# A change to a kernel

A Trainium2 kernel in raw Bass. Each change is traced through the code before it is run; then its result is given, and at the end why.

## The inputs

From the reference program:

~~~python
kernel_name = 'mk_flamingo_gated_d1_seqx_r8_a0ae12'
~~~

The reference program's inputs, by name, type and shape:

~~~text
x: float32 [16, 64, 256]
ctx_2048: float32 [16, 64, 256]
g_xattn: float32 [1]
g_ffn: float32 [1]
L0_xattn_Wq: float32 [64, 64]
L0_xattn_bq: float32 [64]
L0_xattn_Wk: float32 [64, 64]
L0_xattn_bk: float32 [64]
L0_xattn_Wv: float32 [64, 64]
L0_xattn_bv: float32 [64]
L0_xattn_Wo: float32 [64, 64]
L0_xattn_bo: float32 [64]
L0_ffn_w_gating: float32 [2, 256, 1024]
L0_ffn_w_linear: float32 [1024, 256]
~~~

## The kernel

This version passes the check below. Parts that the changes do not touch are left out, as marked.

~~~python
from contextlib import ExitStack
import numpy as np
import concourse.bass as bass
from concourse import mybir
ALU = mybir.AluOpType
ACT = mybir.ActivationFunctionType
AX = mybir.AxisListType
F32 = mybir.dt.float32
BF16 = mybir.dt.bfloat16
I32 = mybir.dt.int32
I16 = mybir.dt.int16
B, CH, T = 16, 64, 256
H, D = 8, 8
HID = 1024
P = 128
TILES = B // 2
UNITS = 2 * H
KC = T // P
EPS = 1e-5
SCORE_SCALE = 1.0 / float(np.sqrt(np.float32(D)))
Q_TERMS = (0, 0, 0, 1, 1, 2)
K_TERMS = (0, 1, 2, 0, 1, 0)
TERMS = len(Q_TERMS)
MAX_ROW = 64
F_CH = HID // P
DIRECT_AT, OUT_AT, TURN_AT, ROTATED_AT, V_AT = 3, 7, 10, 11, 14
PAIRS = F_CH // 2
ROWS = TILES * P
HALF = ROWS // 2
HEAD_ORDER = (0, 2, 4, 6, 1, 3, 5, 7)
E4M3_MAGIC = 1.5 * 2.0 ** 20
E4M3_MIN_NORMAL = 2.0 ** -6
F32_EXPONENT = 0x7F800000
BF16_EXPONENT = 0x7F80
TWO_BF16_ONES = 1.0 + 0x3F80 / 2.0 ** 23
E4M3_MAGIC_BF16 = 1.5 * 2.0 ** 4
def rope_tables():
    theta = (1.0 / np.float32(10000.0) ** (np.arange(0, D // 2, 2, dtype=np.float32) / np.float32(D // 2)))
    angle = np.arange(T, dtype=np.float32)[None, :] * theta.astype(np.float32)[:, None]
    cos, sin = np.ones((D, T), np.float32), np.zeros((D, T), np.float32)
    for d in range(D // 2):
        cos[d] = np.cos(angle[d % 2])
        sin[d] = np.sin(angle[d % 2]) * (-1.0 if d < 2 else 1.0)
    return np.tile(cos, (P // D, 1)), np.tile(sin, (P // D, 1))
def rope_partner():
    d = np.arange(CH) % D
    return np.arange(CH) - d + np.where(d < D // 2, (d + 2) % 4, d)
def flamingo_layer(nc, x, ctx, g_xattn, g_ffn, w_heads, b_heads, wo_bv, w_gating, w_linear, cos_sin, ident, ones, out):
# ... lines 49 to 51 left out
    parts_dram = nc.dram_tensor("parts_dram", (2, 2, P, TERMS, T), BF16, kind="Internal").ap()
    with ExitStack() as stack:
        def sb(name, shape, dt):
            return stack.enter_context(nc.sbuf_tensor(name, shape, dt))
        def sem(name):
            return stack.enter_context(nc.semaphore(name))
# ... lines 58 to 102 left out
        xn_t = sb("xn_t", [P, 2, KC, HALF], BF16)
# ... lines 104 to 106 left out
        w_gate8 = sb("w_gate8", [P, KC * HID], BF16)
        w_up8 = sb("w_up8", [P, KC * HID], BF16)
        w_down8 = sb("w_down8", [P, F_CH * T], BF16)
        gelu_b, up_b = [ctx_sb[:, n * ROWS:(n + 1) * ROWS].bitcast(BF16).rearrange("p (m r) -> p m r", m=2)
                        for n in range(2)]
        act_b = sb("act_b", [P, 2, 2 * HALF], BF16)
        act_pow = sb("act_pow", [P, 2, 2 * HALF], BF16)
        act_sum = sb("act_sum", [P, 2, 2 * HALF], BF16)
        act8 = (q_exp[0], k_exp[0])
        ffn_b = xn_sb[:, 0:TILES * T // 2].bitcast(BF16)
        def bank(name):
            return stack.enter_context(nc.psum_tensor(name, [P, 512], F32))
        exp_ps = [bank(f"exp_ps{n}") for n in range(2)]
        max_ps = [bank(f"max_ps{n}") for n in range(2)]
        pv_ps = [bank(f"pv_ps{n}") for n in range(2)]
        misc_a = bank("misc_a")
        misc_b = bank("misc_b")
        ffn_ps = (max_ps, exp_ps)
        turned_max = [bank[0:2 * UNITS, 0:P // 2].bitcast(BF16) for bank in (misc_b, misc_a)]
        down_banks = (*pv_ps, misc_a, misc_b)
        def pair(buffer, slot):
            return buffer[:, slot]
        def turned_rows(bank):
            return bank[:].bitcast(BF16).rearrange("p (c r) -> p c r", c=KC)
        x_early = sem("x_early")
        x_loaded = sem("x_loaded")
        w_loaded = sem("w_loaded")
        consts_loaded = sem("consts_loaded")
        g_loaded = sem("g_loaded")
        ones_loaded = sem("ones_loaded")
# ... lines 137 to 139 left out
        wts_ready = sem("wts_ready")
# ... lines 141 to 166 left out
        maxrow_ready = sem("maxrow_ready")
# ... lines 168 to 183 left out
        xt_ready = sem("xt_ready")
        up_done = sem("up_done")
        gelu_ready = sem("gelu_ready")
        act_ready = sem("act_ready")
        act8_ready = sem("act8_ready")
        last_act8_ready = sem("last_act8_ready")
        down_done = sem("down_done")
# ... lines 191 to 193 left out
        EARLY = 2
        W_DMAS = 5
        CONST_DMAS = 5
        PARTS_STORED = 6 * 16
        EXPANDED = 3 * 16
        NEWTON_STEPS = 3
        LN_STEPS = 6 + 4 * NEWTON_STEPS
        def wait(eng, s, count):
            if isinstance(count, int) and count <= 0:
                return
            eng.wait_ge(s, count)
        def cols(i, n):
            return bass.ds(i * n, n)
        def run_steps(eng, step):
            def one(k, known):
                step(k, known % 2, *(0 <= known + ahead < TILES for ahead in (3, 2, 1, 0, -1)))
            for k in range(-3, 1):
                one(k, k)
            with eng.Fori(1, TILES - 4, 2) as k:
                one(k, 1)
                one(k + 1, 2)
            for k in range(TILES - 3, TILES):
                one(k, k)
        def is_step(k, *steps):
            return isinstance(k, int) and k in steps
        def rsqrt_start(eng, s, count, moments, norm):
            value, half, y, _ = norm
            eng.tensor_scalar(value, moments, EPS, None, ALU.add).then_inc(s, 1)
            eng.tensor_scalar(half, moments, EPS, -0.5, ALU.add, ALU.mult).then_inc(s, 1)
            eng.wait_ge(s, count + 1)
            eng.tensor_scalar(y.bitcast(I32), value.bitcast(I32), 1, None, ALU.logical_shift_right).then_inc(s, 1)
            eng.wait_ge(s, count + 3)
            eng.tensor_scalar(y.bitcast(I32), y.bitcast(I32), -1.0, float(0x5F3759DF), ALU.mult, ALU.add).then_inc(s, 1)
        def rsqrt_newton(eng, s, count, norm):
            _, half, y, work = norm
            eng.wait_ge(s, count)
            if y.shape[1] == 1:
                eng.scalar_tensor_tensor(work, y, y, half, ALU.mult, ALU.mult).then_inc(s, 1)
                eng.wait_ge(s, count + 1)
            else:
                eng.tensor_tensor(work, y, y, ALU.mult).then_inc(s, 1)
                eng.wait_ge(s, count + 1)
                count += 1
                eng.tensor_tensor(work, work, half, ALU.mult).then_inc(s, 1)
                eng.wait_ge(s, count + 1)
            eng.scalar_tensor_tensor(y, work, 1.5, y, ALU.add, ALU.mult).then_inc(s, 1)
        def round_hidden(eng, m, ready):
            eng.wait_ge(act_ready, 4 * m + 4)
            at = m % PAIRS * 2 * HALF
            eng.tensor_tensor(act8[m // PAIRS][:, at:at + 2 * HALF], act_sum[:, m % 2], act_pow[:, m % 2],
                              ALU.subtract).then_inc(ready, 1)
        def store(eng, s, b):
            eng.dma_start(out_tiles[s][:, 2 * b:2 * b + 2, :], x_sb[64 * s:64 * s + 64, 2 * b * T:(2 * b + 2) * T]
                          .rearrange("c (i t) -> c i t", t=T)).then_inc(out_stored, 16)
        block = stack.enter_context(nc.Block())
        @block.sync
        def _(sp):
            def load_tiles(dst, src, first, last, loaded):
                for s in range(2):
                    sp.dma_start(dst[64 * s:64 * s + 64, first * T:last * T].rearrange("c (i t) -> c i t", t=T),
                                 src[s][:, first:last, :]).then_inc(loaded, 16)
# ... lines 255 to 263 left out
            def fetch_ctx(i, p):
                wait(sp, v_done, i - 1)
                for s in range(2):
                    src = ctx_tiles[s][:, bass.ds(i, 1), :].rearrange("c i t -> c (i t)")
                    sp.dma_start(ctx_v[p][64 * s:64 * s + 64, :], src).then_inc(ctx_v_loaded[p], 16)
            def max_trip(i, p, s):
                sp.wait_ge(maxrow_ready, 2 * i + s + 1)
                sp.dma_start(q_exp[p][MAX_ROW:MAX_ROW + 2, s * H * T:(s + 1) * H * T],
                             max_rows[:, s]).then_inc(max_loaded[s], 16)
            def send_out(i, p):
                part_sems = (part0_ready, part1_ready, part2_ready)
                for part, (first, count) in enumerate(((0, 3), (3, 2), (5, 1))):
                    sp.wait_ge(part_sems[part], i + 1)
                    src = parts[:, part:part + 1, 0:T].broadcast_to((P, count, T))
                    sp.dma_start(parts_dram[p, 0][:, first:first + count, :], src).then_inc(parts_stored, 16)
                for first, count in ((0, 3), (3, 2), (5, 1)):
                    sp.dma_start(parts_dram[p, 1][:, first:first + count, :],
                                 parts[:, 0:count, T:2 * T]).then_inc(parts_stored, 16)
# ... lines 282 to 292 left out
            def step(k, par, project, split, maxima, exps, finish):
                if maxima:
                    bring_in(k + 1, 1 - par, 1)
                if exps:
                    max_trip(k, par, 1)
                if split:
                    if is_step(k, -2):
                        sp.wait_ge(zeroed_v, 3)
                        sp.wait_ge(zeroed_p, 3)
                        for p in range(2):
                            sp.dma_start(k_exp[p][MAX_ROW:MAX_ROW + 2, :].bitcast(F32), ones).then_inc(ones_loaded, 16)
                    fetch_ctx(k + 2, par)
                    send_out(k + 2, par)
                    bring_in(k + 2, par, 0)
                if maxima:
                    max_trip(k + 1, 1 - par, 0)
# ... lines 309 to 315 left out
        def _(pool):
# ... lines 317 to 320 left out
            def load_weights(n):
                if n < 2:
                    src = w_gating[n].rearrange("(c p) f -> p c f", p=P)
                    stage = w_stage[n][:].rearrange("p (c f) -> p c f", c=KC)
                else:
                    src = w_linear.rearrange("(f p) t -> p f t", p=P)
                    stage = w_stage[n][:].rearrange("p (f t) -> p f t", t=T)
                pool.dma_start(stage, src).then_inc(wts_loaded[n], 16)
            def half_of(t, c):
                return t[:, c * HID:(c + 1) * HID]
            def add_weights(n, c):
                pool.wait_ge(wts_pow, 2 * n + 2)
                wait(pool, wts_ready, 2 * n)
                nc.gpsimd.tensor_tensor(half_of(w_sum, c), half_of(w_stage[n], c), half_of(w_pow[n], c),
                                        ALU.add).then_inc(wts_sum, 1)
            def round_weights(n, c):
                pool.wait_ge(wts_sum, 2 * n + c + 1)
                nc.gpsimd.tensor_tensor(half_of((w_gate8, w_up8, w_down8)[n], c), half_of(w_sum, c),
                                        half_of(w_pow[n], c), ALU.subtract).then_inc(wts_ready, 1)
            def split_parts(i):
                pool.wait_ge(qk_ready, i + 1)
# ... lines 342 to 349 left out
            def of_both(t):
                return t.rearrange("p (n t) -> p n t", n=2)
            table = [rope_sb[:, n:n + 1, :].broadcast_to((P, 2, T)) for n in range(2)]
            def rotate_by_cos(i):
                pool.wait_ge(rope_done, 4 * i + 2)
                wait(pool, qk_ready, i)
                nc.gpsimd.tensor_tensor(of_both(by_cos[:]), of_both(rope_a[:]), table[0],
                                        ALU.mult).then_inc(cos_done, 1)
            def rotate_by_sin(i):
                pool.wait_ge(rope_done, 4 * i + 4)
                nc.gpsimd.tensor_tensor(of_both(by_sin[:]), of_both(rope_b[:]), table[1],
                                        ALU.mult).then_inc(sin_done, 1)
                wait(pool, left_ready, i)
                wait(pool, part0_ready, i)
                pool.wait_ge(cos_done, i + 1)
                pool.wait_ge(sin_done, i + 1)
                nc.gpsimd.tensor_tensor(qk[:], by_cos[:], by_sin[:], ALU.add).then_inc(qk_ready, 1)
            norm2_ap = [n[:] for n in norm2]
            def second_newton(i):
                _, half, y, work = norm2_ap
                for n in range(NEWTON_STEPS):
                    base = LN_STEPS * i + 6 + 4 * n
                    pool.wait_ge(ln2, base)
                    nc.gpsimd.tensor_tensor(work, y, y, ALU.mult).then_inc(ln2, 1)
                    pool.wait_ge(ln2, base + 1)
                    nc.gpsimd.tensor_tensor(work, work, half, ALU.mult).then_inc(ln2, 1)
                    pool.wait_ge(ln2, base + 2)
                    nc.gpsimd.tensor_tensor(work, work, one_and_half[:], ALU.add).then_inc(ln2, 1)
                    pool.wait_ge(ln2, base + 3)
                    nc.gpsimd.tensor_tensor(y, work, y, ALU.mult).then_inc(ln2, 1)
            def residual(i):
                pool.wait_ge(y_ready, i + 1)
                nc.gpsimd.tensor_tensor(x_sb[:, cols(i, T)], x_sb[:, cols(i, T)], attn_y[:],
                                        ALU.add).then_inc(x1_ready, 1)
            def round_second(i):
                pool.wait_ge(xn2_ready, 3 * i + 3)
                wait(pool, xnb_ready, i)
                nc.gpsimd.tensor_tensor(xn2_sum[:], xn2[:], xn2_pow[:], ALU.add).then_inc(xn2_summed, 1)
                pool.wait_ge(xn2_summed, i + 1)
                nc.gpsimd.tensor_tensor(xn_b[:, cols(i, T)], xn2_sum[:], xn2_pow[:],
                                        ALU.subtract).then_inc(xnb_ready, 1)
# ... lines 391 to 394 left out
            def step(k, par, project, split, maxima, exps, finish):
                if is_step(k, TILES - 2):
                    round_weights(1, 0)
                    round_weights(1, 1)
                if is_step(k, TILES - 1):
                    add_weights(2, 0)
                    add_weights(2, 1)
                if split:
                    split_parts(k + 2)
                if is_step(k, TILES - 3):
                    add_weights(1, 0)
                if is_step(k, -1):
                    load_weights(2)
                    add_weights(0, 0)
                    add_weights(0, 1)
                if project:
                    rotate_by_cos(k + 3)
                if is_step(k, -1):
                    round_weights(0, 0)
                if finish:
                    residual(k - 1)
                    second_newton(k - 1)
                if project:
                    rotate_by_sin(k + 3)
                if is_step(k, -1):
                    round_weights(0, 1)
                if is_step(k, TILES - 3):
                    add_weights(1, 1)
                if is_step(k, TILES - 1):
                    round_weights(2, 0)
                if finish:
                    round_second(k - 1)
                if is_step(k, TILES - 1):
                    round_weights(2, 1)
            run_steps(pool, step)
            residual(TILES - 1)
            for m in range(2 * PAIRS - 1):
                round_hidden(pool, m, act8_ready)
                if m == 0:
                    round_second(TILES - 1)
        @block.scalar
        def _(act):
            act.wait_ge(zeroed_v, 1)
            w_blocks = w_proj[:].rearrange("c (n d) -> c n d", d=P)
            for s in range(2):
                act.dma_start(w_blocks[64 * s:64 * s + 64, :, 64 * s:64 * s + 64], w_heads).then_inc(w_loaded, 16)
            for s in range(2):
                act.dma_start(b_proj[64 * s:64 * s + 64, :], b_heads).then_inc(w_loaded, 16)
            act.dma_start(rope_sb[:], cos_sin).then_inc(w_loaded, 16)
            for n, g in enumerate((g_xattn, g_ffn)):
                act.dma_start(gates[:, n:n + 1], g.broadcast_to((P, 1))).then_inc(g_loaded, 16)
# ... lines 446 to 448 left out
            def take_bias():
                act.wait_ge(gates_ready, 1)
                act.wait_ge(bias_done, 1)
                nc.scalar.activation(out_bias[:], misc_b[:, 0:1], ACT.Identity, bias=b_proj[:, 4:5]).then_inc(
                    gates_ready, 1)
                act.wait_ge(gates_ready, 2)
                nc.scalar.activation(gated_bo[:], out_bias[:], ACT.Copy, scale=tanh_g[:, 0:1]).then_inc(
                    gates_ready, 1)
            def take_rope(i, direct):
                src, dst = (misc_b, rope_a) if direct else (misc_a, rope_b)
                act.wait_ge(proj_done, 4 * i + (2 if direct else 4))
                wait(act, cos_done if direct else sin_done, i)
                for n in range(2):
                    b = 2 * n + (0 if direct else 1)
                    nc.scalar.activation(dst[:, n * T:(n + 1) * T], src[:, n * T:(n + 1) * T], ACT.Identity,
                                         bias=b_proj[:, b:b + 1]).then_inc(rope_done, 1)
            def take_v(i, p):
                act.wait_ge(v_done, i + 1)
                wait(act, pv_done, 4 * (i - 1))
                dst = v_ext[p][:].rearrange("p (m b) r -> p m b r", b=2)
                src = misc_b[:, 0:2 * P].rearrange("p (m b d) -> p m b d", b=2, d=D)
                for hl in range(2):
                    nc.scalar.copy(dst[:, :, hl, hl * D:(hl + 1) * D], src[:, :, hl, :]).then_inc(v_ready, 1)
            def take_part0(i):
                act.wait_ge(qk_ready, i + 1)
                wait(act, parts_stored, PARTS_STORED * i)
                wait(act, part2_ready, i)
                nc.scalar.copy(parts[:, 0, :], qk[:]).then_inc(part0_ready, 1)
            def take_part1(i):
                act.wait_ge(left_ready, i + 1)
                nc.scalar.copy(parts[:, 1, :], left1[:]).then_inc(part1_ready, 1)
            def take_y(i):
                act.wait_ge(wo_done, i + 1)
                wait(act, x1_ready, i)
                if is_step(i, 0):
                    act.wait_ge(gates_ready, 3)
                nc.scalar.activation(attn_y[:], misc_a[:, 0:T], ACT.Identity, bias=gated_bo[:],
                                     scale=tanh_g[:, 0:1]).then_inc(y_ready, 1)
            def take_max(i, s):
                act.wait_ge(maxt_done, 2 * i + s + 1)
                wait(act, max_loaded[s], 16 * i)
                nc.scalar.copy(max_rows[:, s], turned_max[s]).then_inc(maxrow_ready, 1)
            def take_turned(n, bank, first, count):
                act.wait_ge(xt_done, n + 1)
                at = slice(first % 4 * P, (first % 4 + count) * P)
                nc.scalar.copy(xn_t[:, first // 4, :, at], turned_rows(bank)[:, :, at]).then_inc(xt_ready, 1)
            def step(k, par, project, split, maxima, exps, finish):
                for u in range(UNITS):
                    if exps:
                        act.wait_ge(scores_done, UNITS * k + u + 1)
                        wait(act, pv_done, 4 * k + u // 4 - 1)
                        nc.scalar.activation(probs[:, u % 8, :], exp_ps[u % 2][:], ACT.Exp,
                                             scale=SCORE_SCALE).then_inc(exp_done, 1)
                    if u == 0 and exps:
                        take_v(k, par)
                    if u == 2 and exps:
                        take_max(k, 1)
                    if u == 1 and split:
                        take_part0(k + 2)
                    if u == 4 and split:
                        take_part1(k + 2)
                    if u == 1 and is_step(k, 0):
                        take_bias()
                    if u == 7 and finish:
                        take_y(k - 1)
                    if u == 10 and maxima:
                        take_max(k + 1, 0)
                    if u == DIRECT_AT + 2 and project:
                        take_rope(k + 3, True)
                    if u == ROTATED_AT + 2 and project:
                        take_rope(k + 3, False)
                    if u == 4 and is_step(k, TILES - 1):
                        take_turned(0, misc_b, 0, 4)
            run_steps(act, step)
            def gelu(j, slot, chunk):
                act.wait_ge(up_done, j + 1)
                at = slice(chunk * HALF, (chunk + 1) * HALF)
                nc.scalar.activation(gelu_b[:, slot, at], ffn_ps[chunk][0][:], ACT.Gelu_apprx_tanh).then_inc(
                    gelu_ready, 1)
                nc.scalar.copy(up_b[:, slot, at], ffn_ps[chunk][1][:]).then_inc(gelu_ready, 1)
            def take_down(b):
                act.wait_ge(down_done, b + 1)
                nc.scalar.copy(ffn_b[:, cols(b, 2 * T)], down_banks[b][:]).then_inc(ffnb_ready, 1)
            for m in range(2 * PAIRS):
                wait(act, act_ready, 4 * (m - 2) + 1)
                for chunk in range(2):
                    gelu(2 * m + chunk, m % 2, chunk)
                    if m == 0 and chunk == 0:
                        take_y(TILES - 1)
                if m == 1:
                    take_turned(1, misc_b, TILES // 2, TILES // 2 - 1)
                if m == PAIRS - 1:
                    take_turned(2, misc_a, TILES - 1, 1)
                if m == PAIRS + 1:
                    take_down(0)
                    take_down(1)
            for b in (2, 3):
                take_down(b)
            for b in (2, 3):
                act.wait_ge(out_ready, b + 1)
                store(act, 1, b)
        @block.vector
        def _(dve):
            nc.vector.memset(w_proj[:], 0.0).then_inc(zeroed_v, 1)
            nc.vector.memset(w_out[:], 0.0).then_inc(zeroed_v, 1)
            def first_norm(first, count, base):
# ... lines 555 to 568 left out
                for i in tiles:
                    nc.vector.tensor_scalar(xn_sb[:, i * T:(i + 1) * T], x_sb[:, i * T:(i + 1) * T],
                                            moments[:, i, 0:1], norm1[2][:, i:i + 1], ALU.subtract,
                                            ALU.mult).then_inc(xn_ready, 1)
                return base
            dve.wait_ge(x_early, 32)
# ... lines 575 to 589 left out
            def max_high(i, s):
                dve.wait_ge(reduced, UNITS * i + H * (s + 1))
                wait(dve, maxt_done, 2 * (i - 1) + s + 1)
                nc.vector.tensor_scalar(max_parts[:, s, 0, :], max_cols[:, s, :], -1.0, None,
                                        ALU.mult).then_inc(maxpart_ready, 1)
            def max_low(i, s):
                dve.wait_ge(maxpart_ready, 4 * i + 2 * s + 1)
                nc.vector.scalar_tensor_tensor(max_parts[:, s, 1, :], max_cols[:, s, :], -1.0, max_parts[:, s, 0, :],
                                               ALU.mult, ALU.subtract).then_inc(maxpart_ready, 1)
            blocks = o_t[:].rearrange("p s t -> p (s t)").rearrange("p (n r) -> p n r", r=32)
            def divide(i, p, part):
                if part == 0:
                    dve.wait_ge(pv_done, 4 * (i + 1))
                    nc.vector.transpose(o_t[:].rearrange("p s t -> p (s t)"), pv_ps[p][:]).then_inc(ot_ready, 1)
                if part == 1:
                    dve.wait_ge(ot_ready, i + 1)
                    nc.vector.reciprocal(inv_sum[:], blocks[:, :, 16:18]).then_inc(inv_ready, 1)
                if part == 2:
                    dve.wait_ge(inv_ready, i + 1)
                    heads = blocks[:, :, 0:16].rearrange("p n (b d) -> p n b d", b=2)
                    inv = inv_sum[:].rearrange("p n (b o) -> p n b o", o=1).broadcast_to((P, 2 * T // 32, 2, D))
                    nc.vector.tensor_tensor(heads, heads, inv, ALU.mult).then_inc(scaled, 1)
                if part == 3:
                    dve.wait_ge(scaled, i + 1)
                    wait(dve, wo_done, i)
                    nc.vector.transpose(o_norm[:].rearrange("p s t -> p (s t)"),
                                        o_t[:].rearrange("p s t -> p (s t)")).then_inc(onorm_ready, 1)
            def second_stats(i):
                dve.wait_ge(x1_ready, i + 1)
                nc.vector.bn_stats(stats2[:], x_sb[:, cols(i, T)]).then_inc(ln2, 1)
            def second_moments(i):
                dve.wait_ge(ln2, LN_STEPS * i + 1)
                nc.vector.memset(norm2[3][:], 0.0)
                nc.vector.bn_aggr(moments2[:], stats2[:]).then_inc(ln2, 1)
            def second_guess(i):
                dve.wait_ge(ln2, LN_STEPS * i + 2)
                rsqrt_start(dve, ln2, LN_STEPS * i + 2, moments2[:, 1:2], [n[:] for n in norm2])
            def second_apply(i, steps=LN_STEPS):
                dve.wait_ge(ln2, LN_STEPS * i + steps)
                wait(dve, xnb_ready, i)
                nc.vector.tensor_scalar(xn2[:], x_sb[:, cols(i, T)], moments2[:, 0:1], norm2[2][:], ALU.subtract,
                                        ALU.mult).then_inc(xn2_ready, 1)
            def second_powers(i, part):
                dve.wait_ge(xn2_ready, 3 * i + 1 + part)
                if part == 0:
                    nc.vector.tensor_scalar(xn2_pow[:].bitcast(I32), xn2[:].bitcast(I32), F32_EXPONENT, None,
                                            ALU.bitwise_and).then_inc(xn2_ready, 1)
                else:
                    nc.vector.tensor_scalar(xn2_pow[:], xn2_pow[:], E4M3_MAGIC, E4M3_MAGIC * E4M3_MIN_NORMAL,
                                            ALU.mult, ALU.max).then_inc(xn2_ready, 1)
            def weight_powers(n):
                power = w_pow[n][:]
                dve.wait_ge(wts_loaded[n], 16)
                nc.vector.tensor_scalar(power.bitcast(I32), w_stage[n][:].bitcast(I32), F32_EXPONENT, None,
                                        ALU.bitwise_and).then_inc(wts_pow, 1)
                dve.wait_ge(wts_pow, 2 * n + 1)
                nc.vector.tensor_scalar(power, power, E4M3_MAGIC, E4M3_MAGIC * E4M3_MIN_NORMAL, ALU.mult,
                                        ALU.max).then_inc(wts_pow, 1)
            def step(k, par, project, split, maxima, exps, finish):
                for u in range(UNITS):
                    if maxima:
                        i = k + 1
                        s, h = u // H, u % H
                        dve.wait_ge(max_done, UNITS * i + u + 1)
                        if h == 0:
                            wait(dve, maxpart_ready, 4 * (i - 1) + 2 * s + 2)
                        nc.vector.tensor_reduce(max_cols[:, s, 2 * h:2 * h + 2],
                                                max_ps[u % 2][:].rearrange("p (c t) -> p c t", c=KC),
                                                AX.X, ALU.max).then_inc(reduced, 1)
                    if u == 0 and exps:
                        max_low(k, 1)
                    if u == 0 and is_step(k, TILES - 1):
                        weight_powers(2)
                    if u in (2, 3, 4, 5) and finish:
                        divide(k - 1, 1 - par, u - 2)
                    if u == 8 and maxima:
                        max_high(k + 1, 0)
                    if u == 9 and maxima:
                        max_low(k + 1, 0)
                    if u == 9 and finish:
                        second_stats(k - 1)
                    if u == 10 and finish:
                        second_moments(k - 1)
                    if u == 11 and finish:
                        second_guess(k - 1)
                    if u == 14 and finish:
                        second_apply(k - 1)
                    if u == 15 and finish:
                        second_powers(k - 1, 0)
                    if u == 15 and maxima:
                        max_high(k + 1, 1)
                    if u == 15 and finish:
                        second_powers(k - 1, 1)
                if is_step(k, -2):
                    weight_powers(0)
                    weight_powers(1)
            run_steps(dve, step)
            for part in range(4):
                divide(TILES - 1, 1, part)
            def hidden(m, slot):
                product, power = pair(act_b, slot), pair(act_pow, slot)
                dve.wait_ge(gelu_ready, 4 * m + 4)
                nc.vector.tensor_tensor(product, pair(gelu_b, slot), pair(up_b, slot), ALU.mult).then_inc(act_ready, 1)
                dve.wait_ge(act_ready, 4 * m + 1)
                wait(dve, act8_ready, m - 1)
                nc.vector.tensor_scalar(power.bitcast(I16), product.bitcast(I16), BF16_EXPONENT, None,
                                        ALU.bitwise_and).then_inc(act_ready, 1)
                dve.wait_ge(act_ready, 4 * m + 2)
                nc.vector.tensor_scalar(power, power, E4M3_MAGIC_BF16, E4M3_MAGIC_BF16 * E4M3_MIN_NORMAL, ALU.mult,
                                        ALU.max).then_inc(act_ready, 1)
                dve.wait_ge(act_ready, 4 * m + 3)
                nc.vector.tensor_tensor(pair(act_sum, slot), product, power, ALU.add).then_inc(act_ready, 1)
            def output(b):
                dve.wait_ge(ffnb_ready, b + 1)
                nc.vector.scalar_tensor_tensor(x_sb[:, cols(b, 2 * T)], ffn_b[:, cols(b, 2 * T)], tanh_g[:, 1:2],
                                               x_sb[:, cols(b, 2 * T)], ALU.mult, ALU.add).then_inc(out_ready, 1)
            for m in range(2 * PAIRS):
                hidden(m, m % 2)
                if m == 0:
                    last = TILES - 1
                    second_stats(last)
                    second_moments(last)
                    second_guess(last)
                    for n in range(NEWTON_STEPS):
                        rsqrt_newton(dve, ln2, LN_STEPS * last + 6 + 2 * n, [n[:] for n in norm2])
                    second_apply(last, 6 + 2 * NEWTON_STEPS)
                    second_powers(last, 0)
                    second_powers(last, 1)
                if m in (PAIRS + 1, PAIRS + 2):
                    output(m - PAIRS - 1)
            round_hidden(dve, 2 * PAIRS - 1, last_act8_ready)
            output(2)
            output(3)
        @block.tensor
        def _(pe):
            pe.wait_ge(w_loaded, 16 * W_DMAS)
            def project_bias():
                pe.wait_ge(consts_loaded, 16 * CONST_DMAS)
                pe.wait_ge(v_ready, 2)
                for s in range(2):
                    mm = nc.tensor.matmul(misc_b[64 * s:64 * s + 64, 0:1], w_o, bv_sb, start=True, stop=True)
                mm.then_inc(bias_done, 1)
            def project_part(i, direct, of_k):
                dst, n = (misc_b, 0) if direct else (misc_a, 1)
                if of_k:
                    pe.wait_ge(ctx_early if is_step(i, *range(EARLY)) else ctx_loaded, 32)
                    nc.tensor.matmul(dst[:, T:2 * T], w_proj[:, (2 + n) * P:(3 + n) * P], ctx_sb[:, cols(i, T)],
                                     start=True, stop=True).then_inc(proj_done, 1)
# ... lines 738 to 741 left out
            def project_v(i, p):
                pe.wait_ge(ctx_v_loaded[p], 16 * (i - p) + 32)
                for c in range(KC):
                    mm = nc.tensor.matmul(misc_b[:, c * P:(c + 1) * P], ctx_v[p][:, c * P:(c + 1) * P],
                                          w_proj[:, 4 * P:5 * P],
                                          start=True, stop=True)
                mm.then_inc(v_done, 1)
            def maximum_scores(i, p, u):
                wait(pe, reduced, UNITS * i + u - 1)
                for c in range(KC):
                    mm = nc.tensor.matmul(max_ps[u % 2][:, c * T:(c + 1) * T],
                                          q_exp[p][:, u * T + c * P:u * T + (c + 1) * P],
                                          k_exp[p][:, u * T:(u + 1) * T], start=True, stop=True)
                mm.then_inc(max_done, 1)
            def scores(i, p, u):
                wait(pe, exp_done, UNITS * i + u - 1)
                at = (u // H * H + HEAD_ORDER[u % H]) * T
                for c in range(KC):
                    mm = nc.tensor.matmul(exp_ps[u % 2][:, c * T:(c + 1) * T], k_exp[p][:, at + c * P:at + (c + 1) * P],
                                          q_exp[p][:, at:at + T], start=True, stop=True)
                mm.then_inc(scores_done, 1)
            def weigh(i, p, n):
                s, hl = n // 2, n % 2
                pe.wait_ge(exp_done, UNITS * i + 4 * n + 4)
                if n == 0:
                    pe.wait_ge(v_ready, 2 * (i + 1))
                    wait(pe, ot_ready, i - 1)
                for c in range(KC):
                    for g in range(4):
                        mm = nc.tensor.matmul(pv_ps[p][32 * g:32 * g + 32, s * T:(s + 1) * T],
                                              v_ext[p][:, (c * 2 + s) * H + 2 * g + hl, :],
                                              probs[:, (4 * n + g) % 8, c * T:(c + 1) * T],
                                              start=(hl == 0 and c == 0), stop=(hl == 1 and c == KC - 1))
                mm.then_inc(pv_done, 1)
            def turn_maxima(i, s):
                if is_step(i, 0) and s == 0:
                    pe.wait_ge(zeroed_v, 10)
                pe.wait_ge(maxpart_ready, 4 * i + 2 * s + 2)
                nc.tensor.transpose(turned_max[s], max_parts[:, s].rearrange("p j u -> p (j u)"),
                                    ident_b[:]).then_inc(maxt_done, 1)
            def out_projection(i):
                pe.wait_ge(onorm_ready, i + 1)
                for s in range(2):
                    mm = nc.tensor.matmul(misc_a[64 * s:64 * s + 64, 0:T], w_o, o_norm[:, s, :], start=True,
                                          stop=True)
                mm.then_inc(wo_done, 1)
            def turn_rows(bank, first, count):
                pe.wait_ge(xnb_ready, first + count)
                for c in range(KC):
                    for i in range(first, first + count):
                        mm = nc.tensor.transpose(turned_rows(bank)[:, c, i % 4 * P:(i % 4 + 1) * P],
                                                 xn_b[:, i * T + c * P:i * T + (c + 1) * P], ident_b[:])
                mm.then_inc(xt_done, 1)
            def step(k, par, project, split, maxima, exps, finish):
                def capped(i, by):
                    return by * (min(i, TILES - 1) + 1) if isinstance(i, int) else by * (i + 1)
                for u in range(UNITS):
                    if maxima:
                        if u == 0 and is_step(k, -1):
                            pe.wait_ge(ones_loaded, 32)
                        if u % H == 0:
                            pe.wait_ge(expanded[u // H], EXPANDED * (k + 2))
                        maximum_scores(k + 1, 1 - par, u)
                    if exps:
                        if u % H == 0:
                            pe.wait_ge(max_loaded[u // H], 16 * (k + 1))
                        scores(k, par, u)
                    if u == 1 and finish:
                        weigh(k - 1, 1 - par, 3)
                    if u == 2 and exps:
                        wait(pe, rope_done, capped(k + 2, 4))
                        wait(pe, y_ready, k - 1)
                        turn_maxima(k, 1)
                    if u == 1 and is_step(k, 0):
                        project_bias()
                    if u == DIRECT_AT and project:
                        if is_step(k, 0):
                            pe.wait_ge(gates_ready, 2)
                        wait(pe, rope_done, 4 * (k + 3))
                        wait(pe, v_ready, 2 * (k + 1))
                        project_part(k + 3, True, False)
                    if u == DIRECT_AT + 1 and project:
                        project_part(k + 3, True, True)
                    if u == OUT_AT and finish:
                        wait(pe, maxrow_ready, capped(k, 2))
                        out_projection(k - 1)
                    if u == TURN_AT and maxima:
                        if project:
                            pe.wait_ge(rope_done, 4 * (k + 3) + 2)
                        wait(pe, v_ready, 2 * (k + 1))
                        turn_maxima(k + 1, 0)
                    if u == ROTATED_AT and project:
                        wait(pe, rope_done, 4 * (k + 3))
                        wait(pe, maxrow_ready, 2 * (k + 1))
                        wait(pe, y_ready, k)
                        project_part(k + 3, False, False)
                    if u == ROTATED_AT + 1 and project:
                        project_part(k + 3, False, True)
                    if u == V_AT and maxima:
                        wait(pe, maxrow_ready, 2 * (k + 1) + 1)
                        project_v(k + 1, 1 - par)
                    if u == 3 and is_step(k, TILES - 1):
                        pe.wait_ge(v_ready, 2 * TILES)
                        turn_rows(misc_b, 0, 4)
                    if u in (5, 9, 13) and exps:
                        weigh(k, par, (u - 5) // 4)
            run_steps(pe, step)
            def gate_and_up(j, f, half, slot):
                wait(pe, gelu_ready, 2 * (j - 1))
                for w, dst in zip((w_gate8, w_up8), ffn_ps[slot]):
                    for c in range(KC):
                        mm = nc.tensor.matmul(dst[:], w[:, bass.ds(f * P + c * HID, P)], xn_t[:, half, c, :],
                                              start=(c == 0), stop=(c == KC - 1))
                mm.then_inc(up_done, 1)
            def down(at, bank):
                for f in range(F_CH):
                    mm = nc.tensor.matmul(bank[:, 0:T], act8[:, bass.ds(at + f * HALF, P)],
                                          w_down8[:, f * T:(f + 1) * T], start=(f == 0), stop=(f == F_CH - 1))
                mm.then_inc(down_done, 1)
            weigh(TILES - 1, 1, 3)
            def gate_and_up(j, f, half, slot):
                wait(pe, gelu_ready, 2 * (j - 1))
                for w, dst in zip((w_gate8, w_up8), ffn_ps[slot]):
                    for c in range(KC):
                        mm = nc.tensor.matmul(dst[:], w[:, bass.ds(f * P + c * HID, P)], xn_t[:, half, c, :],
                                              start=(c == 0), stop=(c == KC - 1))
                mm.then_inc(up_done, 1)
            def down(m):
                half, first = m // PAIRS, 2 * (m % PAIRS)
                if m < 2 * PAIRS - 1:
                    pe.wait_ge(act8_ready, m + 1)
                else:
                    pe.wait_ge(last_act8_ready, 1)
                for n in range(TILES // 2):
                    for f in (first, first + 1):
                        at = f * HALF + n * P
                        mm = nc.tensor.matmul(down_banks[half * 2 + n // 2][:, n % 2 * T:(n % 2 + 1) * T],
                                              act8[half][:, at:at + P],
                                              w_down8[:, f * T:(f + 1) * T], start=(f == 0 and n % 2 == 0),
                                              stop=(f == F_CH - 1 and n % 2 == 1))
                    if first + 2 == F_CH and n % 2 == 1:
                        mm.then_inc(down_done, 1)
            pe.wait_ge(wts_ready, 4)
            pe.wait_ge(xt_ready, 1)
            for m in range(2 * PAIRS):
                for n in range(2):
                    gate_and_up(2 * m + n, 2 * (m % PAIRS) + n, m // PAIRS, n)
                    if m == 0 and n == 0:
                        pe.wait_ge(maxrow_ready, 2 * TILES)
                        out_projection(TILES - 1)
                if m == 2:
                    pe.wait_ge(wts_ready, 6)
                    pe.wait_ge(ot_ready, TILES)
                if m == PAIRS - 1:
                    pe.wait_ge(y_ready, TILES)
                    turn_rows(misc_a, TILES - 1, 1)
                if m > 1:
                    down(m - 2)
                if m == 1:
                    turn_rows(misc_b, TILES // 2, TILES // 2 - 1)
                if m == PAIRS - 1:
                    pe.wait_ge(xt_ready, 3)
            down(2 * PAIRS - 2)
            down(2 * PAIRS - 1)
def kernel(x, ctx_2048, g_xattn, g_ffn, L0_xattn_Wq, L0_xattn_bq, L0_xattn_Wk, L0_xattn_bk, L0_xattn_Wv, L0_xattn_bv,
           L0_xattn_Wo, L0_xattn_bo, L0_ffn_w_gating, L0_ffn_w_linear):
    import concourse.bacc as bacc
    from concourse.bass_utils import run_bass_kernel_spmd
    partner = rope_partner()
    cos, sin = rope_tables()
    def column(b):
        return np.asarray(b).reshape(CH, 1)
    def turned(w):
        return np.asarray(w).T
# ... lines 916 to 928 left out
    args = [nc.dram_tensor(name, a.shape, mybir.dt.from_np(a.dtype), kind="ExternalInput").ap()
            for name, a in arrays.items()]
    out = nc.dram_tensor("out", (B, CH, T), F32, kind="ExternalOutput").ap()
# ... lines 932 to 934 left out
~~~

## The check

Each version is built for the chip and then run in the instruction-level simulator with its race detector on. The run must end, and the outputs must be finite and agree with the reference within bounds. A version can fail by a data race, a semaphore race, a deadlock, NaN or inf, wrong values, a read of memory that it has not written, or a refusal by the build. The simulator fills memory that was never written with NaN and refuses most reads of bytes that still belong to an earlier tile.

## Change 1, to the kernel above

~~~diff
--- before.py
+++ after.py
@@ -23,7 +23,11 @@
 TERMS = len(Q_TERMS)
 MAX_ROW = 64
 F_CH = HID // P
+EARLY_AT = (4, 7, 10, 13)
+OUT_LAST = 4
+HIDDEN_AT = 10
 DIRECT_AT, OUT_AT, TURN_AT, ROTATED_AT, V_AT = 3, 7, 10, 11, 14
+EARLY_CHUNKS = 4
 PAIRS = F_CH // 2
 ROWS = TILES * P
 HALF = ROWS // 2
@@ -121,7 +125,8 @@
         pv_ps = [bank(f"pv_ps{n}") for n in range(2)]
         misc_a = bank("misc_a")
         misc_b = bank("misc_b")
-        ffn_ps = (max_ps, exp_ps)
+        def ffn_ps(j):
+            return max_ps if j < EARLY_CHUNKS or j % 2 == 0 else exp_ps
         turned_max = [bank[0:2 * UNITS, 0:P // 2].bitcast(BF16) for bank in (misc_b, misc_a)]
         down_banks = (*pv_ps, misc_a, misc_b)
         def pair(buffer, slot):
@@ -427,10 +432,11 @@
                 if is_step(k, TILES - 1):
                     round_weights(2, 1)
             run_steps(pool, step)
-            residual(TILES - 1)
             for m in range(2 * PAIRS - 1):
                 round_hidden(pool, m, act8_ready)
-                if m == 0:
+                if m == 1:
+                    residual(TILES - 1)
+                if m == 2:
                     round_second(TILES - 1)
         @block.scalar
         def _(act):
@@ -492,6 +498,14 @@
                 act.wait_ge(xt_done, n + 1)
                 at = slice(first % 4 * P, (first % 4 + count) * P)
                 nc.scalar.copy(xn_t[:, first // 4, :, at], turned_rows(bank)[:, :, at]).then_inc(xt_ready, 1)
+            def gelu(j):
+                slot, at = j // 2 % 2, slice(j % 2 * HALF, (j % 2 + 1) * HALF)
+                if j % 2 == 0:
+                    wait(act, act_ready, 4 * (j // 2 - 2) + 1)
+                act.wait_ge(up_done, j + 1)
+                nc.scalar.activation(gelu_b[:, slot, at], ffn_ps(j)[0][:], ACT.Gelu_apprx_tanh).then_inc(
+                    gelu_ready, 1)
+                nc.scalar.copy(up_b[:, slot, at], ffn_ps(j)[1][:]).then_inc(gelu_ready, 1)
             def step(k, par, project, split, maxima, exps, finish):
                 for u in range(UNITS):
                     if exps:
@@ -517,25 +531,21 @@
                         take_rope(k + 3, True)
                     if u == ROTATED_AT + 2 and project:
                         take_rope(k + 3, False)
-                    if u == 4 and is_step(k, TILES - 1):
+                    if u - 1 in EARLY_AT and is_step(k, TILES - 1):
+                        gelu(EARLY_AT.index(u - 1))
+                    if u == 2 and is_step(k, TILES - 1):
                         take_turned(0, misc_b, 0, 4)
             run_steps(act, step)
-            def gelu(j, slot, chunk):
-                act.wait_ge(up_done, j + 1)
-                at = slice(chunk * HALF, (chunk + 1) * HALF)
-                nc.scalar.activation(gelu_b[:, slot, at], ffn_ps[chunk][0][:], ACT.Gelu_apprx_tanh).then_inc(
-                    gelu_ready, 1)
-                nc.scalar.copy(up_b[:, slot, at], ffn_ps[chunk][1][:]).then_inc(gelu_ready, 1)
             def take_down(b):
                 act.wait_ge(down_done, b + 1)
                 nc.scalar.copy(ffn_b[:, cols(b, 2 * T)], down_banks[b][:]).then_inc(ffnb_ready, 1)
             for m in range(2 * PAIRS):
-                wait(act, act_ready, 4 * (m - 2) + 1)
-                for chunk in range(2):
-                    gelu(2 * m + chunk, m % 2, chunk)
-                    if m == 0 and chunk == 0:
+                for j in (2 * m, 2 * m + 1):
+                    if j >= EARLY_CHUNKS:
+                        gelu(j)
+                    if j == OUT_LAST:
                         take_y(TILES - 1)
-                if m == 1:
+                if m == PAIRS - 2:
                     take_turned(1, misc_b, TILES // 2, TILES // 2 - 1)
                 if m == PAIRS - 1:
                     take_turned(2, misc_a, TILES - 1, 1)
@@ -645,6 +655,19 @@
                 dve.wait_ge(wts_pow, 2 * n + 1)
                 nc.vector.tensor_scalar(power, power, E4M3_MAGIC, E4M3_MAGIC * E4M3_MIN_NORMAL, ALU.mult,
                                         ALU.max).then_inc(wts_pow, 1)
+            def hidden(m, slot):
+                product, power = pair(act_b, slot), pair(act_pow, slot)
+                dve.wait_ge(gelu_ready, 4 * m + 4)
+                nc.vector.tensor_tensor(product, pair(gelu_b, slot), pair(up_b, slot), ALU.mult).then_inc(act_ready, 1)
+                dve.wait_ge(act_ready, 4 * m + 1)
+                wait(dve, act8_ready, m - 1)
+                nc.vector.tensor_scalar(power.bitcast(I16), product.bitcast(I16), BF16_EXPONENT, None,
+                                        ALU.bitwise_and).then_inc(act_ready, 1)
+                dve.wait_ge(act_ready, 4 * m + 2)
+                nc.vector.tensor_scalar(power, power, E4M3_MAGIC_BF16, E4M3_MAGIC_BF16 * E4M3_MIN_NORMAL, ALU.mult,
+                                        ALU.max).then_inc(act_ready, 1)
+                dve.wait_ge(act_ready, 4 * m + 3)
+                nc.vector.tensor_tensor(pair(act_sum, slot), product, power, ALU.add).then_inc(act_ready, 1)
             def step(k, par, project, split, maxima, exps, finish):
                 for u in range(UNITS):
                     if maxima:
@@ -680,32 +703,24 @@
                         max_high(k + 1, 1)
                     if u == 15 and finish:
                         second_powers(k - 1, 1)
+                    if u == HIDDEN_AT and is_step(k, TILES - 1):
+                        hidden(0, 0)
+                if is_step(k, TILES - 1):
+                    hidden(1, 1)
                 if is_step(k, -2):
                     weight_powers(0)
                     weight_powers(1)
             run_steps(dve, step)
             for part in range(4):
                 divide(TILES - 1, 1, part)
-            def hidden(m, slot):
-                product, power = pair(act_b, slot), pair(act_pow, slot)
-                dve.wait_ge(gelu_ready, 4 * m + 4)
-                nc.vector.tensor_tensor(product, pair(gelu_b, slot), pair(up_b, slot), ALU.mult).then_inc(act_ready, 1)
-                dve.wait_ge(act_ready, 4 * m + 1)
-                wait(dve, act8_ready, m - 1)
-                nc.vector.tensor_scalar(power.bitcast(I16), product.bitcast(I16), BF16_EXPONENT, None,
-                                        ALU.bitwise_and).then_inc(act_ready, 1)
-                dve.wait_ge(act_ready, 4 * m + 2)
-                nc.vector.tensor_scalar(power, power, E4M3_MAGIC_BF16, E4M3_MAGIC_BF16 * E4M3_MIN_NORMAL, ALU.mult,
-                                        ALU.max).then_inc(act_ready, 1)
-                dve.wait_ge(act_ready, 4 * m + 3)
-                nc.vector.tensor_tensor(pair(act_sum, slot), product, power, ALU.add).then_inc(act_ready, 1)
             def output(b):
                 dve.wait_ge(ffnb_ready, b + 1)
                 nc.vector.scalar_tensor_tensor(x_sb[:, cols(b, 2 * T)], ffn_b[:, cols(b, 2 * T)], tanh_g[:, 1:2],
                                                x_sb[:, cols(b, 2 * T)], ALU.mult, ALU.add).then_inc(out_ready, 1)
             for m in range(2 * PAIRS):
-                hidden(m, m % 2)
-                if m == 0:
+                if m > 1:
+                    hidden(m, m % 2)
+                if m == 2:
                     last = TILES - 1
                     second_stats(last)
                     second_moments(last)
@@ -792,6 +807,17 @@
                         mm = nc.tensor.transpose(turned_rows(bank)[:, c, i % 4 * P:(i % 4 + 1) * P],
                                                  xn_b[:, i * T + c * P:i * T + (c + 1) * P], ident_b[:])
                 mm.then_inc(xt_done, 1)
+            def gate_and_up(j):
+                half, f = j // F_CH, j % F_CH
+                if j < EARLY_CHUNKS + 1:
+                    wait(pe, gelu_ready, 2 * j)
+                elif j > EARLY_CHUNKS + 1:
+                    pe.wait_ge(gelu_ready, 2 * (j - 1))
+                for w, dst in zip((w_gate8, w_up8), ffn_ps(j)):
+                    for c in range(KC):
+                        mm = nc.tensor.matmul(dst[:], w[:, c * HID + f * P:c * HID + (f + 1) * P], xn_t[:, half, c, :],
+                                              start=(c == 0), stop=(c == KC - 1))
+                mm.then_inc(up_done, 1)
             def step(k, par, project, split, maxima, exps, finish):
                 def capped(i, by):
                     return by * (min(i, TILES - 1) + 1) if isinstance(i, int) else by * (i + 1)
@@ -840,32 +866,17 @@
                     if u == V_AT and maxima:
                         wait(pe, maxrow_ready, 2 * (k + 1) + 1)
                         project_v(k + 1, 1 - par)
-                    if u == 3 and is_step(k, TILES - 1):
+                    if u == 1 and is_step(k, TILES - 1):
                         pe.wait_ge(v_ready, 2 * TILES)
                         turn_rows(misc_b, 0, 4)
+                    if u in EARLY_AT and is_step(k, TILES - 1):
+                        if u == EARLY_AT[0]:
+                            pe.wait_ge(wts_ready, 4)
+                            pe.wait_ge(xt_ready, 1)
+                        gate_and_up(EARLY_AT.index(u))
                     if u in (5, 9, 13) and exps:
                         weigh(k, par, (u - 5) // 4)
             run_steps(pe, step)
-            def gate_and_up(j, f, half, slot):
-                wait(pe, gelu_ready, 2 * (j - 1))
-                for w, dst in zip((w_gate8, w_up8), ffn_ps[slot]):
-                    for c in range(KC):
-                        mm = nc.tensor.matmul(dst[:], w[:, bass.ds(f * P + c * HID, P)], xn_t[:, half, c, :],
-                                              start=(c == 0), stop=(c == KC - 1))
-                mm.then_inc(up_done, 1)
-            def down(at, bank):
-                for f in range(F_CH):
-                    mm = nc.tensor.matmul(bank[:, 0:T], act8[:, bass.ds(at + f * HALF, P)],
-                                          w_down8[:, f * T:(f + 1) * T], start=(f == 0), stop=(f == F_CH - 1))
-                mm.then_inc(down_done, 1)
-            weigh(TILES - 1, 1, 3)
-            def gate_and_up(j, f, half, slot):
-                wait(pe, gelu_ready, 2 * (j - 1))
-                for w, dst in zip((w_gate8, w_up8), ffn_ps[slot]):
-                    for c in range(KC):
-                        mm = nc.tensor.matmul(dst[:], w[:, bass.ds(f * P + c * HID, P)], xn_t[:, half, c, :],
-                                              start=(c == 0), stop=(c == KC - 1))
-                mm.then_inc(up_done, 1)
             def down(m):
                 half, first = m // PAIRS, 2 * (m % PAIRS)
                 if m < 2 * PAIRS - 1:
@@ -881,13 +892,12 @@
                                               stop=(f == F_CH - 1 and n % 2 == 1))
                     if first + 2 == F_CH and n % 2 == 1:
                         mm.then_inc(down_done, 1)
-            pe.wait_ge(wts_ready, 4)
-            pe.wait_ge(xt_ready, 1)
+            pe.wait_ge(maxrow_ready, 2 * TILES)
             for m in range(2 * PAIRS):
-                for n in range(2):
-                    gate_and_up(2 * m + n, 2 * (m % PAIRS) + n, m // PAIRS, n)
-                    if m == 0 and n == 0:
-                        pe.wait_ge(maxrow_ready, 2 * TILES)
+                for j in (2 * m, 2 * m + 1):
+                    if j >= EARLY_CHUNKS:
+                        gate_and_up(j)
+                    if j == OUT_LAST:
                         out_projection(TILES - 1)
                 if m == 2:
                     pe.wait_ge(wts_ready, 6)
@@ -897,7 +907,7 @@
                     turn_rows(misc_a, TILES - 1, 1)
                 if m > 1:
                     down(m - 2)
-                if m == 1:
+                if m == PAIRS - 2:
                     turn_rows(misc_b, TILES // 2, TILES // 2 - 1)
                 if m == PAIRS - 1:
                     pe.wait_ge(xt_ready, 3)
~~~

### Trace

1. Hunks in order.
- Constants: `EARLY_AT`, `OUT_LAST`, `HIDDEN_AT`, `EARLY_CHUNKS` are added.
- `ffn_ps` becomes a function: `max_ps` for j < 4 and for even j, otherwise `exp_ps`.
- Pool tail: `residual(7)` moves to after `round_hidden` m = 1, and `round_second(7)` to after m = 2.
- ACT: `gelu(j)` moves ahead of `step` with its `act_ready` wait. Chunks 0..3 run at u = 5, 8, 11, 14 of k = 7, and `take_turned(0)` moves from u = 4 to u = 2.
- ACT tail: `take_y(7)` moves to after j = 4, and `take_turned(1)` to m = 2.
- DVE: `hidden` moves ahead of `step`. `hidden(0, 0)` runs at u = 10 of k = 7, and `hidden(1, 1)` at the end of k = 7. The last norm moves to m = 2.
- PE: `gate_and_up(j)` moves ahead of `step`. `turn_rows(misc_b, 0, 4)` moves to u = 1, and chunks 0..3 run at u = 4, 7, 10, 13.
- PE removal: two old `gate_and_up`, an unused `down`, and the statement `weigh(TILES - 1, 1, 3)` between them.
- PE tail: `maxrow_ready` wait first, chunks from j = 4, `out_projection(7)` after j = 4, and `turn_rows(misc_b, 4, 3)` at m = 2.

2. Flags of the last trip. TILES = 8. At k = 7, `0 <= known + ahead < TILES` for ahead 3, 2, 1, 0, -1 gives project, split and maxima false, exps true (7) and finish true (6).

3. Are `max_ps` banks free for chunk 0 at u = 4? Their last user is `maximum_scores(7, ...)` at k = 6, read by DVE `tensor_reduce`. At u = 2 of k = 7 PE runs `turn_maxima(7, 1)` behind `pe.wait_ge(maxpart_ready, 4 * i + 2 * s + 2)` = 32. The last increments behind it come from `max_high(7, 1)`, which waits `reduced` >= 128, and from `max_low(7, 1)` after it. All reductions are over, so this closes.

4. Chunks 1..4 reuse both `max_ps` banks. `wait(pe, gelu_ready, 2 * j)` asks for 2, 4, 6, 8, that is, both ACT reads of the previous chunk. This closes by that line. For j = 5 neither branch waits and the target is `exp_ps`; that is followed in step 9.

5. Does `turn_rows(misc_b, 0, 4)` at u = 1 overwrite `misc_b` too early? `project_v(7)` filled it at k = 6, and `pe.wait_ge(v_ready, 2 * TILES)` = 16 covers both ACT copies of `take_v(7)`. The other reader, `take_max(7, 0)`, was covered at k = 6 u = 14 by `wait(pe, maxrow_ready, 2 * (k + 1) + 1)` = 15. `turned_max[1]` lies in `misc_a`. It closes.

6. Do the early chunks close a wait cycle inside k = 7?
- PE u = 4 waits `wts_ready` 4, which Pool supplies at k = 6, and `xt_ready` 1, from ACT u = 2. `take_turned` needs `xt_done` 1 from PE u = 1.
- ACT u = 2 also has `take_max(7, 1)`, needing `maxt_done` 16 from PE u = 2, before u = 4.
- ACT u = 14 runs `gelu(3)` after its exp, which needs scores 14. PE issues chunk 3 at u = 13 and then scores 14 without waiting for that gelu.
- The exp at u = 14 waits `pv_done` 4*7 + 3 - 1 = 30, given by `weigh(7, ..., 0)` and `(..., 1)` at u = 5 and 9.
- DVE u = 10 waits `gelu_ready` 4, from ACT u = 8. ACT u = 7 `take_y(6)` needs `wo_done` 7 from PE u = 7, which needs `onorm_ready` 7 from DVE u = 5. No DVE step before u = 10 waits for a gelu.
The last trip therefore proceeds.

7. Memory used early. `gelu_b` and `up_b` lie in `ctx_sb`, whose last printed PE read is `project_part(7, ...)` at k = 4. ACT consumed `proj_done` for it, and ACT is the writer. `act8` is `q_exp[0]`, `k_exp[0]`; tile 7 uses parity 1, and the last parity-0 matmuls are at k = 6. Pool's first write waits `act_ready` 4, which follows `gelu_ready` 4 and `up_done` 2 from later PE matmuls. The Trainium skill's TensorE page says matmuls start and complete in program order. No fault appears here. In `gate_and_up`, `c * HID + f * P` selects the same columns as the old `bass.ds`.

8. The removed statement. Which calls of `weigh` remain for tile 7?
- `if u in (5, 9, 13) and exps: weigh(k, par, (u - 5) // 4)` at k = 7 gives n = 0, 1, 2.
- `if u == 1 and finish: weigh(k - 1, 1 - par, 3)` at k = 7 gives tile 6, n = 3. Tile 7's n = 3 would need a trip k = 8.
- `run_steps` ends with `for k in range(TILES - 3, TILES)`, so k = 8 does not occur.
- After `run_steps(pe, step)` the new code goes to `def down(m)`, then `pe.wait_ge(maxrow_ready, 2 * TILES)`, then the loop over m. No added line calls `weigh`.
`mm.then_inc(pv_done, 1)` inside `weigh` is the only printed increment. Its total is now 7 * 4 + 3 = 31. The PE lines left out lie in `project_part`, and the diff touches none of them.

9. Who waits for 32? After `run_steps(dve, step)`, DVE runs `divide(TILES - 1, 1, part)`, whose part 0 has `dve.wait_ge(pv_done, 4 * (i + 1))` = 4 * 8 = 32. With 31 it never passes. Consequences:
- `onorm_ready` stays at 7. PE issues chunk 4 and then `out_projection(7)`, which waits `onorm_ready` 8 and stops.
- PE never reaches chunk 5, so the unguarded `exp_ps` write of step 4 is not issued. With the missing call present, that `onorm_ready` wait would also order the write after `exp_done`.
- ACT runs `gelu(4)`, then `take_y(7)` waits `wo_done` 8 and stops.
- Pool runs `round_hidden` 0 and 1, then `residual(7)` waits `y_ready` 8 and stops.
DVE, PE, ACT and Pool are all held.

10. Does anything fail before the hang? `hidden(0)` and `hidden(1)` write separate slots; their `act8_ready` waits have counts -1 and 0 and are skipped, with no earlier content to protect. `gelu(4)` reuses slot 0 behind `act_ready` >= 1, the product that read slot 0. Pool writes `act8` at two column ranges nobody reads yet, since `down(0)` is at m = 2, beyond the stop. No earlier race is found.

11. Operands: the gelu, copy, tensor and matmul forms match the old ones, with PSUM read by ACT only. No new buffer is allocated. The build has no visible reason to refuse.

12. Weighing. The one certain fault is the lost `weigh(TILES - 1, 1, 3)`: `pv_done` ends at 31 against a wait for 32 on every schedule. Nothing examined fails earlier, so the forecast is a hang.

Verdict before the run: it deadlocks (chance of passing: 2 in 100).

### Result

The version deadlocked.

~~~text
DeadlockException: Deadlock detected!
simulate(): machine quiescent with 26 timeline(s) still parked — deadlock:
  core 0 I-1334: parked on SemWait { wait: SyncWait { sync_type: semaphore, id: 150, ant_name: Some("wo_done"), wait_mode: sem_ge_imm, wait_value: Some(8), wait_reg: None }, receive_overhead_ns: 4 }
  core 0 I-2097: parked on SemWait { wait: SyncWait { sync_type: semaphore, id: 145, ant_name: Some("pv_done"), wait_mode: sem_ge_imm, wait_value: Some(32), wait_reg: None }, receive_overhead_ns: 7 }
  core 0 I-291: parked on SemWait { wait: SyncWait { sync_type: semaphore, id: 166, ant_name: Some("out_ready"), wait_mode: sem_ge_imm, wait_value: Some(1), wait_reg: None }, receive_overhead_ns: 0 }
  core 0 I-3389: parked on SemWait { wait: SyncWait { sync_type: semaphore, id: 149, ant_name: Some("onorm_ready"), wait_mode: sem_ge_imm, wait_value: Some(8), wait_reg: None }, receive_overhead_ns: 29 }
[cut]
~~~

## Trying a fix

Steps 8 and 9 found this fault. The message parks one wait on `pv_done` at 32, which `divide(7, 1, 0)` needs; the removed `weigh(TILES - 1, 1, 3)` leaves 31. The waits for `onorm_ready` 8 and `wo_done` 8 follow from it. The call must return after `run_steps(pe, step)`.

~~~diff
--- before.py
+++ after.py
@@ -878,4 +878,5 @@
                         weigh(k, par, (u - 5) // 4)
             run_steps(pe, step)
+            weigh(TILES - 1, 1, 3)
             def down(m):
                 half, first = m // PAIRS, 2 * (m % PAIRS)
~~~

The call raises `pv_done` to 32 and completes the sums of tile 7, so the chain through `onorm_ready`, `wo_done` and `y_ready` reaches 8. Its own wait for `exp_done` 128 also puts chunk 5's unguarded write to `exp_ps` after every exp read. The tail from m = 2 now runs for the first time; its counts and bank reuse close on the printed lines. What remains is an alias or reader in the left-out lines. Chance of passing: 90 in 100.

The patched version passed the check.

The patched version passed, so the restored call brings `pv_done` to 32 and the tail runs to its end with correct values; it was not run on a chip. The failed run had already reached chunk 4 and `gelu(4)` at m = 2, since ACT stopped at `wo_done` 8 behind them, so only the tail beyond them ran for the first time. The patch cures the fault. It keeps the early chunks, the later `take_y(7)` and the later last norm, and gives up nothing of the change. The call adds no order beyond what the kernel had before the change.

## Why change 1 failed

The deciding rule comes from the code: a wait for 32 with 31 increments can never be met, on any schedule. Before the change the call stood between the two old `gate_and_up` definitions and supplied the 32nd increment. A chip would hang too (not run); the Trainium skill's page on debugging hangs lists unsatisfiable semaphore waits as a cause.

The trace in hindsight. The forecast of a hang was right. Step 8 decided it by counting, and step 9 matched the count against the final wait; both hold. The result bears out the stops that step 9 gave for DVE, PE and ACT; the printed part of the message does not show Pool's wait on `y_ready` 8. The doubt over chunk 5 and `exp_ps`, raised in step 4 and closed in step 9, is settled in the checker by the patched version, which keeps those lines. Step 8 noted the lines left out in `project_part`; the parked wait shows that nothing there supplied the missing increment.

To carry over. When a change deletes or moves a block of helper definitions in a pipelined kernel, look for bare calls between them, and recount each semaphore that such a call increments up to the last trip's final wait.
